# A change to a kernel

A Trainium2 kernel in Tile for eight cores. Each change is traced through the code before it is run; then its result is given, and at the end why.

## The inputs

From the reference program:

~~~python
kernel_name = 'mk_seq_postln_d1_jaxref_r4_f3a9bd'
~~~

The reference program's inputs, by name, type and shape, before any split over the cores:

~~~text
L0_attn_x: bfloat16 [8, 512, 256]
L0_attn_Wqkv: bfloat16 [256, 768]
L0_attn_Wo: bfloat16 [256, 256]
L0_ffn_norm_weight: bfloat16 [256]
L0_ffn_router_w: bfloat16 [8, 256]
L0_ffn_sw1: bfloat16 [256, 1024]
L0_ffn_sb1: bfloat16 [1024]
L0_ffn_sw2: bfloat16 [1024, 256]
L0_ffn_sb2: bfloat16 [256]
L0_ffn_ew1: bfloat16 [8, 256, 1024]
L0_ffn_eb1: bfloat16 [8, 1024]
L0_ffn_ew2: bfloat16 [8, 1024, 256]
L0_ffn_eb2: bfloat16 [8, 256]
~~~

## The kernel

This version passes the check below. Parts that the changes do not touch are left out, as marked.

~~~python
from contextlib import ExitStack
import numpy as np
from concourse import mybir
import concourse.bass as bass
BF = mybir.dt.bfloat16
F32 = mybir.dt.float32
U32 = mybir.dt.uint32
AF = mybir.ActivationFunctionType
OP = mybir.AluOpType
AX = mybir.AxisListType
C = 96
def input_shard_spec():
    return {"L0_attn_x": (("core_a", "core_b", "hbm"), None, None)}
def _consts():
    p = np.arange(128)
    cb = np.zeros((128, 128 * 3 + C + 8), np.float32)
    cb[:, 0:128] = np.eye(128)
    cb[:, 128:256] = p[:, None] < p[None, :]
    cb[:, 256:384] = 1.0
    cb[:, 384:384 + C] = np.arange(1, C + 1)[None]
    cb[:, 384 + C - 1] = -1.0
    cb[:, 384 + C:] = (p[:, None] // 16) == np.arange(8)[None]
    inv = 1.0 / 10000.0 ** (np.arange(0, 16, 2) / 16)
    fr = np.outer(np.arange(512), inv)
    emb = np.concatenate([fr, fr], -1)
    cos = np.cos(emb).T
    sin = np.sin(emb).T.copy()
    sin[:8] *= -1.0
    tab = np.concatenate([np.tile(cos, (8, 1)), np.tile(sin, (8, 1))], 1)
    cf = np.zeros((128, 128 + 8 + 2 + 4 + 48 + 1), np.float32)
    cf[:, 0:128] = np.eye(128)
    cf[:, 128:136] = np.arange(8)[None]
    cf[:, 136] = (p // 16) % 2 == 0
    cf[:, 137] = (p // 16) % 2 == 1
    cf[:, 138:142] = -0.5
    wm = np.zeros((128, 6, 8), np.float32)
    for t in range(4):
        for i in range(2):
            wm[i * 64:(i + 1) * 64, t, 2 * t + i] = 1
    for t in range(2):
        for i in range(4):
            wm[i * 32:(i + 1) * 32 - 1, 4 + t, 4 * t + i] = 1
    cf[:, 142:190] = wm.reshape(128, 48)
    cf[31::32, 190] = 1.0
    return cb, tab, cf
def kernel(tc, ins, outs):
    nc = tc.nc
    import ml_dtypes
# ... lines 49 to 53 left out
    with (
        tc.tile_pool(name="w", bufs=1) as wp,
        tc.tile_pool(name="s", bufs=2) as sp,
    ):
        x_sb = wp.tile([128, 4, 256], BF, name="x_sb")
        nc.sync.dma_start(out=x_sb[:], in_=x[0].rearrange("(a p) d -> p a d", p=128))
        cb = wp.tile([128, 384 + C + 8], BF, name="cb")
        nc.scalar.dma_start(out=cb[:, 0:128], in_=cb_d[:, 0:128])
        wqkv = wp.tile([128, 2, 768], BF, name="wqkv")
        wsrc = ins["L0_attn_Wqkv"].rearrange("(c p) n -> p c n", p=128)
        nc.sync.dma_start(out=wqkv[:, :, 256:512], in_=wsrc[:, :, 256:512])
        nc.scalar.dma_start(out=wqkv[:, :, 0:256], in_=wsrc[:, :, 0:256])
        tab = wp.tile([128, 2, 512], BF, name="tab")
        nc.scalar.dma_start(out=tab[:], in_=tab_d[:].rearrange("p (c n) -> p c n", c=2))
        nc.sync.dma_start(out=wqkv[:, :, 512:768], in_=wsrc[:, :, 512:768])
        cf = wp.tile([128, 191], F32, name="cf")
        nc.sync.dma_start(out=cf[:], in_=cf_d[:])
        nc.sync.dma_start(out=cb[:, 128:], in_=cb_d[:, 128:])
        R = wp.tile([128, 128], BF, name="R")
        nc.gpsimd.memset(R[:], 0.0)
        nc.sync.dma_start(out=R[0:64], in_=ins["L0_ffn_eb1"].rearrange("e (m p) -> (e m) p", p=128))
        nc.sync.dma_start(out=R[64:72], in_=ins["L0_ffn_sb1"].rearrange("(m p) -> m p", p=128))
        nc.sync.dma_start(out=R[72:74], in_=ins["L0_ffn_norm_weight"].rearrange("(m p) -> m p", p=128))
        nc.sync.dma_start(out=R[74:90], in_=ins["L0_ffn_router_w"].rearrange("e (c p) -> (e c) p", p=128))
        wo = wp.tile([128, 2, 256], BF, name="wo")
        nc.sync.dma_start(out=wo[:], in_=ins["L0_attn_Wo"].rearrange("(c p) n -> p c n", p=128))
        sw1 = wp.tile([128, 2, 1024], BF, name="sw1")
        nc.sync.dma_start(out=sw1[:], in_=ins["L0_ffn_sw1"].rearrange("(c p) n -> p c n", p=128))
        w1 = [wp.tile([128, 2, 1024], BF, name=f"w1_{e}") for e in range(8)]
        w2 = [wp.tile([128, 8, 256], BF, name=f"w2_{e}") for e in range(8)]
        for e in range(8):
            nc.sync.dma_start(out=w1[e][:], in_=ins["L0_ffn_ew1"][e].rearrange("(c p) n -> p c n", p=128))
            nc.sync.dma_start(out=w2[e][:], in_=ins["L0_ffn_ew2"][e].rearrange("(c p) n -> p c n", p=128))
        b2 = wp.tile([9, 256], BF, name="b2")
        nc.sync.dma_start(out=b2[0:8], in_=ins["L0_ffn_eb2"][:, :])
        nc.sync.dma_start(out=b2[8:9], in_=ins["L0_ffn_sb2"].rearrange("(o n) -> o n", o=1))
        sw2 = wp.tile([128, 8, 256], BF, name="sw2")
        nc.sync.dma_start(out=sw2[:], in_=ins["L0_ffn_sw2"].rearrange("(c p) n -> p c n", p=128))
        ident = cb[:, 0:128]
        tri = cb[:, 128:256]
        ones = cb[:, 256:384]
        iota1 = cb[:, 384:384 + C]
        identf = cf[:, 0:128]
        iota8 = cf[:, 128:136]
        me = cf[:, 136:137]
        mo = cf[:, 137:138]
        wmask = cf[:, 142:190]
        vcol = cf[:, 190:191]
        V, A, P, T = nc.vector, nc.scalar, nc.gpsimd, nc.tensor
        clk = dict(P=12.4, A=9.0, D=9.2, G=9.4)
        ev = {}
        cols = []
        INF = 1e9
        def rdy(keys):
            return max([ev.get(k, INF) if isinstance(k, (str, tuple)) else k for k in keys] + [0.0])
        def run(e, cost, dep=0.0, key=None):
            s = max(clk[e], dep)
            clk[e] = s + cost
            if key is not None:
                ev[key] = clk[e] + 0.1
            return clk[e] + 0.1
        def mm(out, lhsT, rhs, start=True, stop=True, n=None, cost=None, w=1.0):
            T.matmul(out, lhsT=lhsT, rhs=rhs, start=start, stop=stop)
            n = n or rhs.free_size()
            c = cost if cost is not None else max(0.027, n * 0.000513 + 0.002)
            clk["P"] += c
            cols.append((clk["P"], n * w))
        def tp(out, in_, idn, cost=0.068):
            T.transpose(out, in_, idn)
            clk["P"] += cost
            cols.append((clk["P"], 128))
        def pend():
            return clk["P"] + 0.2
        def pick(ca, cd, dep):
            ta = max(clk["A"], dep) + ca
            td = max(clk["D"], dep) + cd
            return "A" if ta <= td else "D"
        pools = {}
        def S_tile(dt=F32):
            return pools["p"].tile([128, 2, 512 if dt == F32 else 1024], dt, name="S", tag="S", bufs=2)
        ph = dict(m=0, nb=3, b=None)
        mfree = [0.0] * 8
        def bank_ready(k=0):
            return mfree[(ph["m"] + k) % ph["nb"]]
        def bank(dt=F32):
            ph["b"] = ph["m"] % ph["nb"]
            ph["m"] += 1
            return pools["p"].tile([128, 512 if dt == F32 else 1024], dt, name="m", tag="m", bufs=ph["nb"])
        def release(t, b=None):
            mfree[ph["b"] if b is None else b] = t + 0.1
        def all_banks():
            pools["s"].close()
            pools["s"] = ExitStack()
            pools["p"] = pools["s"].enter_context(tc.tile_pool(name="ps2", bufs=1, space=bass.MemoryType.PSUM))
            t = max(mfree[0:3])
            mfree[:] = mfree[0:3] + [clk["A"] + 0.1] * 4 + [clk["D"] + 0.1]
            ph.update(m=0, nb=8)
        def evac(kind, out, in_, n, sc=None, key=None, eng=None):
            d = pend()
            ca, cd = n / 1200 + 0.06, n / 960 + 0.07
            e = eng or pick(ca, cd, d)
            if e == "A":
                if sc is None:
                    A.copy(out, in_)
                else:
                    A.activation(out, in_, AF.Copy, scale=sc)
            elif sc is None:
                V.tensor_copy(out, in_)
            else:
                V.tensor_scalar(out=out, in0=in_, scalar1=sc, scalar2=None, op0=OP.mult)
            return run(e, ca if e == "A" else cd, d, key)
        ET = mybir.EngineType
        with tc.manual_schedule(engines={ET.PE, ET.Activation, ET.DVE, ET.Pool}):
            pools["s"] = ExitStack()
            pools["p"] = pools["s"].enter_context(tc.tile_pool(name="ps", bufs=1, space=bass.MemoryType.PSUM))
            wz = wp.tile([128, 512], BF, name="wz")
# ... lines 170 to 173 left out
            va = wp.tile([128, 4, 16, 17], BF, name="va")
            P.memset(va[:, :, :, 16:17], 1.0)
            def dummy():
                b = bank()
                mm(b[:, 0:512], wz[:, 0:128], wz[:])
                release(clk["P"] - 0.1)
            xT = wp.tile([128, 2, 512], BF, name="xT")
            for c in range(2):
                pt = bank(BF)
                for a in range(4):
                    tp(pt[:, a * 128:(a + 1) * 128], x_sb[:, a, c * 128:(c + 1) * 128], ident, 0.107)
                release(evac("x", xT[:, c, :], pt[:, 0:512], 512, eng="AD"[1 - c]))
            for i in range(3):
                T.matmul(wt[:, i % 2, :], lhsT=wz[:, 0:128], rhs=wz[:], start=True, stop=True)
            clk["P"] += 1.0
            wr = wp.tile([128, 2, 512], BF, name="wr")
            src = wqkv[:, :, 0:512].rearrange("p c (h s f) -> p c h s f", s=2, f=8)
            dst = wr[:].rearrange("p c (h s f) -> p c h s f", s=2, f=8)
# ... lines 192 to 197 left out
            run("D", 0.4)
            run("A", 0.7)
            kT = [wp.tile([128, 512], BF, name=f"kT{g}") for g in range(2)]
            qE = [wp.tile([128, 512], BF, name=f"qE{g}") for g in range(2)]
            qO = [wp.tile([128, 512], BF, name=f"qO{g}") for g in range(2)]
            def rope(dstt, pa, raw, lo, n):
                t1 = sp.tile([128, 512], BF, name="t1", tag="t1", bufs=2)
                t2 = sp.tile([128, 512], BF, name="t2", tag="t2", bufs=2)
                V.tensor_tensor(out=t1[:, :n], in0=pa, in1=tab[:, 0, lo:lo + n], op=OP.mult)
                V.tensor_tensor(out=t2[:, :n], in0=raw, in1=tab[:, 1, lo:lo + n], op=OP.mult)
                V.tensor_tensor(out=dstt, in0=t1[:, :n], in1=t2[:, :n], op=OP.add)
            def proj(o, w, off, lo, n):
                for c in range(2):
                    mm(o, w[:, c, off:off + 128], xT[:, c, lo:lo + n], start=c == 0, stop=c == 1)
            def kproj(g):
# ... lines 213 to 226 left out
                raw = sp.tile([128, 512], BF, name="raw", tag="raw", bufs=3)
                A.copy(raw[:], pr)
                ta = run("A", 0.48, pend())
                rope(kT[g][:], pa, raw[:], 0, 512)
                td = run("D", 1.35, pend(), f"k{g}")
                if g:
                    release(td - 0.8, b1)
                    release(ta, b2)
            def qmask(g, lo, n, e):
                for dstt, msk in ((qE[g], me), (qO[g], mo)):
                    e.tensor_scalar(out=dstt[:, lo:lo + n], in0=qr[g][:, lo:lo + n], scalar1=msk, scalar2=None, op0=OP.mult)
            qr = [wp.tile([128, 512], BF, name=f"qr{g}") for g in range(2)]
            def qfirst(g):
                b = bank()
                proj(b[:, 0:128], wqkv, g * 128, 0, 128)
                proj(b[:, 128:256], wr, g * 128, 0, 128)
                rope(qr[g][:, 0:128], b[:, 0:128], b[:, 128:256], 0, 128)
                release(run("D", 0.6, pend()))
                qmask(g, 0, 128, V)
                run("D", 0.35, 0, f"q{g}_0")
            def qrest(g):
                yield ["bank", "bank2"]
                pa = bank()
                b1 = ph["b"]
                proj(pa[:, 0:384], wqkv, g * 128, 128, 384)
                pr = bank()
                b2 = ph["b"]
                proj(pr[:, 0:384], wr, g * 128, 128, 384)
                raw = sp.tile([128, 512], BF, name="raw", tag="raw", bufs=3)
                release(evac("r", raw[:, 0:384], pr[:, 0:384], 384, eng="A"), b2)
                rope(qr[g][:, 128:512], pa[:, 0:384], raw[:, 0:384], 128, 384)
                td = run("D", 1.1, pend())
                release(td - 0.6, b1)
                qmask(g, 128, 384, P)
                run("G", 2.3, td)
                for q in range(1, 4):
                    ev[f"q{g}_{q}"] = clk["G"] + 0.1
            def vproj():
                for a2 in range(2):
                    yield ["bank"]
                    pv = bank()
                    for j in range(2):
                        a = a2 * 2 + j
                        for c in range(2):
                            mm(pv[:, j * 256:(j + 1) * 256], xT[:, c, a * 128:(a + 1) * 128], wqkv[:, c, 512:768], start=c == 0, stop=c == 1)
                    release(evac("v", va[:, a2 * 2:a2 * 2 + 2, :, 0:16], pv[:].rearrange("p (a h f) -> p a h f", f=16, a=2), 512, key="va", eng="D"))
                    if a2 == 0:
                        ev.pop("va")
            Rt = wp.tile([128, 90], F32, name="Rt")
            ngb = wp.tile([128, 64], BF, name="ngb")
            rw = wp.tile([128, 2, 8], F32, name="rw")
# ... lines 278 to 281 left out
            meanf = wp.tile([128, 128], F32, name="meanf")
            P.memset(meanf[:], 1.0 / 256)
            def small():
# ... lines 285 to 288 left out
                for c in range(2):
                    P.tensor_scalar(out=rw[:, c, :], in0=Rt[:, 74:90].rearrange("p (e c) -> p c e", c=2)[:, c, :], scalar1=nw[:, c:c + 1], scalar2=None, op0=OP.mult)
                yield ["bank", clk["D"] + 1.0]
                pr = bank()
                for c in range(2):
                    mm(pr[:, 0:8], meanf[:], rw[:, c, :], start=c == 0, stop=c == 1, cost=0.3)
                V.tensor_tensor(out=rw[:], in0=rw[:], in1=pr[:, 0:8].unsqueeze(1).to_broadcast([128, 2, 8]), op=OP.subtract)
                release(run("D", 0.15, pend()))
                P.tensor_scalar(out=ngb[:], in0=Rt[:, 0:64], scalar1=-1.0, scalar2=None, op0=OP.mult)
                run("G", 0.5)
            on = [wp.tile([128, 256], BF, name=f"on{q}") for q in range(4)]
            PAIRS = [(g, par, ip) for g in range(2) for par in range(2) for ip in range(2)]
            Ot = {}
            pts = {}
            def emit_S(n):
                q, (g, par, ip) = n // 8, PAIRS[n % 8]
                qq = (qO if par else qE)[g]
                st = S_tile()
                for kt in range(4):
                    for b in range(2):
                        r0 = (2 * ip + b) * 32
                        mm(st[:, b, kt * 128:(kt + 1) * 128], kT[g][r0:r0 + 32, kt * 128:(kt + 1) * 128], qq[r0:r0 + 32, q * 128:(q + 1) * 128], cost=0.027, w=0.25)
                clk["P"] += 0.1
                pt = sp.tile([128, 2, 512], BF, name="pt", tag="pt", bufs=5)
                A.activation(pt[:].rearrange("p a b -> p (a b)"), st[:].rearrange("p a b -> p (a b)"), AF.Exp, scale=0.25)
                t = run("A", 0.905, pend(), f"x{n}")
                pts[n] = pt
            def emit_AV(n):
                pt = pts.pop(n)
                q, (g, par, ip) = n // 8, PAIRS[n % 8]
                if n % 8 == 0:
                    Ot[q] = pools["p"].tile([128, 16, 17], F32, name="O", tag="O", bufs=1)
                O = Ot[q]
                for b in range(2):
                    h = g * 8 + (2 * ip + b) * 2 + par
                    for kt in range(4):
                        mm(O[:, h, :], pt[:, b, kt * 128:(kt + 1) * 128], va[:, kt, h, :], start=kt == 0, stop=kt == 3, cost=0.03)
                if n % 8 == 7:
                    rec = sp.tile([128, 16, 1], F32, name="rec", tag="rec")
                    V.reciprocal(rec[:], O[:, :, 16:17])
                    V.tensor_tensor(out=on[q][:].rearrange("p (h f) -> p h f", f=16), in0=O[:, :, 0:16], in1=rec[:].to_broadcast([128, 16, 16]), op=OP.mult)
                    run("D", 0.63, pend(), f"on{q}")
            st_ = {}
            for hf in range(2):
                st_[hf] = dict(
                    nb=wp.tile([128, 2, 256], BF, name=f"nb{hf}"), x1=wp.tile([128, 2, 256], F32, name=f"x1{hf}"),
                    nTb=wp.tile([128, 2, 256], BF, name=f"nTb{hf}"), cmb=wp.tile([128, 2, 9], BF, name=f"cmb{hf}"),
                    msk=wp.tile([128, 2, 8], BF, name=f"msk{hf}"), G=wp.tile([128, 2, 768], BF, name=f"G{hf}"),
                    cmbT=wp.tile([9, 256], BF, name=f"cmbT{hf}"), hs=wp.tile([128, 8, 256], BF, name=f"hs{hf}"),
                    mine=wp.tile([128, 2, 256], BF, name=f"mine{hf}"),
                )
                P.memset(st_[hf]["cmb"][:, :, 8:9], 1.0)
            def ln_stats(src, tag):
                st6 = sp.tile([128, 6], F32, name="st6" + tag, tag="st6" + tag)
                mv = sp.tile([128, 2], F32, name="mv" + tag, tag="mv" + tag)
                V.bn_stats(st6[:], src)
                V.bn_aggr(mv[:], st6[:])
                return mv
            def rsqrt(out, in_):
                P.tensor_tensor(out=out, in0=in_, in1=cf[:, 138:139], op=OP.pow)
            def chain(q):
                hf, tt = q // 2, q % 2
                s = st_[hf]
                yield [f"on{q}", "bank"]
                onT = sp.tile([128, 2, 128], BF, name="onT", tag="onT")
# ... lines 354 to 356 left out
                t = evac("o", onT[:].rearrange("p a b -> p (a b)"), pt[:, 0:256], 256)
                release(t)
                yield [t, "bank"]
                pw = bank()
                for c in range(2):
                    mm(pw[:, 0:256], onT[:, c, :], wo[:, c, :], start=c == 0, stop=c == 1)
                r = sp.tile([128, 256], F32, name="r", tag="r")
                V.tensor_tensor(out=r[:], in0=pw[:, 0:256], in1=x_sb[:, q, :], op=OP.add)
                t = run("D", 0.34, pend())
                release(t)
                yield [t, "bank"]
                pt = bank()
                for c in range(2):
                    tp(pt[:, c * 128:(c + 1) * 128], r[:, c * 128:(c + 1) * 128], identf, 0.2)
                rT = sp.tile([128, 2, 128], F32, name="rT", tag="rT")
                tn = evac("r", rT[:].rearrange("p a b -> p (a b)"), pt[:, 0:256], 256)
                release(tn)
                mv = ln_stats(r[:], "a")
                ve = sp.tile([128, 2], F32, name="ve", tag="ve")
                V.tensor_scalar(out=ve[:, 0:1], in0=mv[:, 1:2], scalar1=1e-5, scalar2=None, op0=OP.add)
                V.scalar_tensor_tensor(out=ve[:, 1:2], in0=ve[:, 0:1], scalar=1e-8, in1=mv[:, 1:2], op0=OP.mult, op1=OP.add)
                rs = sp.tile([128, 2], F32, name="rs", tag="rs")
                rsqrt(rs[:, 1:2], ve[:, 1:2])
                rsqrt(rs[:, 0:1], ve[:, 0:1])
                t = run("D", 1.1)
                run("G", 0.5, t, f"rs{q}")
                run("G", 0.5)
                yield [tn, "bank"]
                pl = bank()
                for c in range(2):
                    mm(pl[:, 0:8], rT[:, c, :], rw[:, c, :], start=c == 0, stop=c == 1, cost=0.45)
                vm = sp.tile([128, 8], F32, name="vm", tag="vm")
                vi = sp.tile([128, 8], U32, name="vi", tag="vi")
                lg = sp.tile([128, 8], F32, name="lg", tag="lg")
                vif = sp.tile([128, 2], F32, name="vif", tag="vif")
                m1 = sp.tile([128, 8], F32, name="m1", tag="m1")
                V.tensor_copy(lg[:], pl[:, 0:8])
                release(run("D", 0.15, pend()))
                V.max(vm[:], lg[:])
                V.max_index(vi[:], vm[:], lg[:])
                V.tensor_copy(vif[:], vi[:, 0:2])
                V.tensor_scalar(out=m1[:], in0=iota8, scalar1=vif[:, 0:1], scalar2=None, op0=OP.is_equal)
                V.scalar_tensor_tensor(out=s["msk"][:, tt, :], in0=iota8, scalar=vif[:, 1:2], in1=m1[:], op0=OP.is_equal, op1=OP.add)
                tm = run("D", 1.1)
                yield ["np", f"rs{q}", tm - 1.0]
                V.tensor_scalar(out=s["nb"][:, tt, :], in0=r[:], scalar1=mv[:, 0:1], scalar2=rs[:, 1:2], op0=OP.subtract, op1=OP.mult)
                run("D", 0.33, ev[f"rs{q}"], f"nb{q}")
                P.tensor_scalar(out=s["x1"][:, tt, :], in0=r[:], scalar1=mv[:, 0:1], scalar2=rs[:, 0:1], op0=OP.subtract, op1=OP.mult)
                run("G", 1.2, 0, f"x1{q}")
                pb = sp.tile([128, 8], F32, name="pb", tag="pb")
                nrs = sp.tile([128, 1], F32, name="nrs", tag="nrs")
                V.tensor_scalar(out=nrs[:], in0=rs[:, 1:2], scalar1=-1.0, scalar2=None, op0=OP.mult)
                A.activation(pb[:], lg[:], AF.Exp, scale=nrs[:])
                te = run("A", 0.1, run("D", 0.1))
                yield [tm, "bank"]
                pc = bank()
                if tt:
                    mm(pc[:, 0:8], ones, s["msk"][:, 0, :], start=True, stop=False)
                mm(pc[:, 0:8], tri, s["msk"][:, tt, :], start=not tt, stop=True)
                pos = sp.tile([128, 8], F32, name="pos", tag="pos")
                V.scalar_tensor_tensor(out=pos[:], in0=pc[:, 0:8], scalar=1.0, in1=s["msk"][:, tt, :], op0=OP.add, op1=OP.mult)
# ... lines 418 to 438 left out
                        V.tensor_scalar(out=s["nTb"][:, c, tt * 128:(tt + 1) * 128], in0=pt[:, c * 128:(c + 1) * 128], scalar1=nw[:, c:c + 1], scalar2=None, op0=OP.mult)
                release(run(e, 0.5 if e == "A" else 0.42, pend(), f"nTb{q}"))
                yield ["np", te]
                den = sp.tile([128, 1], F32, name="den", tag="den")
# ... lines 443 to 446 left out
                V.reciprocal(den[:], den[:])
                V.scalar_tensor_tensor(out=s["cmb"][:, tt, 0:8], in0=pb[:], scalar=den[:], in1=s["msk"][:, tt, :], op0=OP.mult, op1=OP.mult)
                t = run("D", 1.15, te)
                P.tensor_copy(Gv[:, :, 31], s["cmb"][:, tt, 0:8])
                run("G", 0.2, t, f"cm{q}")
                yield [t, "bank"]
                pt = bank(BF)
                tp(pt[0:9, 0:128], s["cmb"][:, tt, :], ident)
                release(evac("c", s["cmbT"][:, tt * 128:(tt + 1) * 128], pt[0:9, 0:128], 128, key=f"ct{q}"))
            def shared(hf, lo, n, qs):
                s = st_[hf]
                per = 512 // n
                for m0 in range(0, 8, per):
                    yield [f"nTb{q}" for q in qs] + ["bank", 24.0]
                    b = bank()
                    for j in range(per):
                        for c in range(2):
                            mm(b[:, j * n:(j + 1) * n], sw1[:, c, (m0 + j) * 128:(m0 + j + 1) * 128], s["nTb"][:, c, lo:lo + n], start=c == 0, stop=c == 1)
                    ca, cd = per * (n / 1200 + 0.06), per * (n / 960 + 0.07)
                    e = pick(ca, cd, pend())
                    for j in range(per):
                        o, i, bi = s["hs"][:, m0 + j, lo:lo + n], b[:, j * n:(j + 1) * n], sb1T[:, m0 + j:m0 + j + 1]
                        if e == "A":
                            A.activation(o, i, AF.Relu, bias=bi)
                        else:
                            V.tensor_scalar(out=o, in0=i, scalar1=bi, scalar2=0.0, op0=OP.add, op1=OP.max)
                    release(run(e, ca if e == "A" else cd, pend(), f"hs{hf}_{lo}"))
            def moe_gather(hf):
                s = st_[hf]
                qs = (2 * hf, 2 * hf + 1)
                XT = sp.tile([128, 2, 8, C], BF, name="XT", tag="XT")
                s["XT"] = XT
                for lo, wd, o in ((0, 64, 0), (64, 32, 512)):
                    for c in range(2):
                        yield [f"G{q}" for q in qs] + [f"nb{q}" for q in qs] + ["bank"] + ([f"cm{q}" for q in qs] if lo else [])
                        pg = bank()
                        for tt in range(2):
                            mm(pg[:, 0:8 * wd], s["nb"][:, tt, c * 128:(c + 1) * 128], s["G"][:, tt, o:o + 8 * wd], start=tt == 0, stop=tt == 1)
                        release(evac("g", XT[:, c, :, lo:lo + wd], pg[:, 0:8 * wd].rearrange("p (e s) -> p e s", s=wd), 8 * wd, nw[:, c:c + 1], key=f"XT{hf}_{lo}_{c}"))
            def moe_ffn1(hf):
# ... lines 487 to 489 left out
                for e in range(8):
                    h = sp.tile([128, 8, C], BF, name="hT", tag="hT", bufs=8)
# ... lines 492 to 510 left out
            def moe_aux(hf):
                s = st_[hf]
                qs = (2 * hf, 2 * hf + 1)
                ST = sp.tile([128, 6, 256], BF, name="ST", tag="ST")
                ws = sp.tile([128, 6], F32, name="ws", tag="ws")
                wt8 = sp.tile([128, 6, 8], F32, name="wt8", tag="wt8")
                s["ST"], s["ws"] = ST, ws
                yield [f"G{q}" for q in qs] + [f"cm{q}" for q in qs] + ["bank"]
                pws = bank()
                for t6 in range(6):
                    for tt in range(2):
                        mm(pws[:, t6 * 8:t6 * 8 + 8], s["G"][:, tt, t6 * 128:(t6 + 1) * 128], s["cmb"][:, tt, 0:8], start=tt == 0, stop=tt == 1, cost=0.03)
                V.tensor_tensor(out=wt8[:].rearrange("p a b -> p (a b)"), in0=pws[:, 0:48], in1=wmask, op=OP.mult)
                release(run("D", 0.13, pend()))
                V.tensor_reduce(ws[:], wt8[:], axis=AX.X, op=OP.add)
                V.tensor_scalar(out=ws[:, 4:6], in0=ws[:, 4:6], scalar1=vcol, scalar2=None, op0=OP.add)
                run("D", 0.5, 0, f"ws{hf}")
                for lo, hi in ((0, 4), (4, 6)):
                    yield ["bank"]
# ... lines 530 to 535 left out
            def moe_ffn2(hf):
                s = st_[hf]
                ysb = sp.tile([128, 6, 256], BF, name="ysb", tag="ysb")
                s["ysb"] = ysb
                for t6 in (0, 1, 4, 2, 3, 5):
                    es, lo, w = ((2 * t6, 2 * t6 + 1), 0, 64) if t6 < 4 else (tuple(range(4 * (t6 - 4), 4 * (t6 - 4) + 4)), 64, 32)
                    for i, e in enumerate(es):
                        pass
                    yield [f"h{hf}_{e}_{m}" for e in es for m in (0, 4)] + [f"ws{hf}", "bank"] + [24.1 + 3.2 * e for e in es]
                    py = bank()
                    for m in range(8):
                        for i, e in enumerate(es):
                            mm(py[i * w:(i + 1) * w, 0:256], s["hT"][e][:, m, lo:lo + w], w2[e][:, m, :], start=m == 0, stop=m == 7, cost=0.133 / len(es) + 0.004)
                    release(evac("y", ysb[:, t6, :], py[:, 0:256], 256, s["ws"][:, t6:t6 + 1], key=f"y{hf}_{t6}"))
            def moe_out(hf, tt):
                s = st_[hf]
                q = 2 * hf + tt
                ks = [f"hs{hf}_{tt * 128}"] if hf == 0 else ["hs1_0"]
                yield [f"y{hf}_{t}" for t in range(6)] + ks + [f"ST{hf}_0", f"ST{hf}_4", f"x1{q}", f"ct{q}", "bank", 50.0]
                o = bank()[:, 0:256]
                bk = ph["b"]
                sl = slice(tt * 128, (tt + 1) * 128)
                for m in range(8):
                    mm(o, s["hs"][:, m, sl], sw2[:, m, :], start=m == 0, stop=False)
                mm(o, s["cmbT"][:, sl], b2[:], start=False, stop=False)
                for t6 in range(6):
                    mm(o, s["ST"][:, t6, sl], s["ysb"][:, t6, :], start=False, stop=t6 == 5)
                z = sp.tile([128, 256], F32, name="z", tag="z")
                V.tensor_tensor(out=z[:], in0=o, in1=s["x1"][:, tt, :], op=OP.add)
                release(run("D", 0.34, pend()), bk)
                mv = ln_stats(z[:], "z")
                rs = sp.tile([128, 1], F32, name="rz", tag="rz")
                V.tensor_scalar(out=rs[:], in0=mv[:, 1:2], scalar1=1e-5, scalar2=None, op0=OP.add)
                rsqrt(rs[:], rs[:])
                run("G", 0.5, run("D", 0.9), f"rz{q}")
                yield ["np", f"rz{q}"]
                V.tensor_scalar(out=s["mine"][:, tt, :], in0=z[:], scalar1=mv[:, 0:1], scalar2=rs[:], op0=OP.subtract, op1=OP.mult)
                run("D", 0.33, ev[f"rz{q}"], f"mine{q}")
                if tt == 1:
                    send(hf)
            def send(hf):
                s = st_[hf]
                every = [wp.tile([128, 8, 256], BF, name=f"every{hf}_{tt}") for tt in range(2)]
                with tc.collective(replica_groups=[list(range(8))], shared_outs=[e[:] for e in every], sems=2) as cc:
                    for tt in range(2):
                        cc.remote_dma_broadcast_einops(every[tt][:], s["mine"][:, tt, :], remote_sem=cc.sems[tt], repeat="R p f -> S p R f")
                    for tt in range(2):
                        cc.wait_inc(cc.sems[tt], 16, acquire=[every[tt][:]])
                        q = 2 * hf + tt
                        nc.sync.dma_start(out=outs[0][:, q * 128:(q + 1) * 128, :].rearrange("r p d -> p r d"), in_=every[tt][:])
            tasks = []
            def add(pri, gen):
                try:
                    w = next(gen)
                except StopIteration:
                    return
                tasks.append([pri, gen, w])
                tasks.sort(key=lambda t: t[0])
            def advance(t):
                try:
                    t[2] = next(t[1])
                except StopIteration:
                    tasks.remove(t)
            def wait_of(w):
                r = 0.0
                for k in w:
                    if k == "bank":
                        r = max(r, bank_ready())
                    elif k == "bank2":
                        r = max(r, bank_ready(1))
                    elif k != "np":
                        r = max(r, rdy([k]))
                return r
# ... lines 609 to 615 left out
            def first1():
                yield ["bank"]
                qfirst(1)
# ... lines 619 to 642 left out
            while tasks or nA < 32:
                t = clk["P"]
                hit = True
                while hit:
                    hit = False
                    for tk in list(tasks):
                        if "np" in tk[2] and wait_of(tk[2]) <= t + 0.1:
                            advance(tk)
                            hit = True
                cand = []
                if nS < 32:
                    g = PAIRS[nS % 8][0]
                    cand.append((rdy([f"k{g}", f"q{g}_{nS // 8}", f"x{nS - 2}"]) - 0.1, "S"))
                if nA < nS:
                    w = [f"x{nA}", "va"] + ([f"on{nA // 8 - 1}"] if nA % 8 == 0 and nA else [])
                    cand.append((rdy(w), "AV"))
                for tk in tasks:
                    if "np" not in tk[2]:
                        cand.append((wait_of(tk[2]), tk))
                nps = [wait_of(tk[2]) for tk in tasks if "np" in tk[2]]
                if not cand and not nps:
                    break
                ok = [c for c in cand if c[0] <= t + 0.03]
                if not ok:
                    tn = min([c[0] for c in cand] + nps)
                    assert tn < INF, [tk[2] for tk in tasks]
                    w = sum(c for (tt_, c) in cols if tt_ > t - 3.4)
                    if tn - t > 0.2 and w < 5200 and nA < 32 and bank_ready() <= t:
                        dummy()
                    else:
                        clk["P"] = max(tn, t + 0.02)
                    continue
                c = ok[0][1]
                if c == "S":
                    emit_S(nS)
                    nS += 1
                elif c == "AV":
                    emit_AV(nA)
                    nA += 1
                    if nA == 32:
                        all_banks()
# ... lines 684 to 687 left out
~~~

## The check

Each version is built for the chip and then run in the instruction-level simulator with its race detector on. The run must end, and the outputs must be finite and agree with the reference within bounds. A version can fail by a data race, a semaphore race, a deadlock, NaN or inf, wrong values, a read of memory that it has not written, or a refusal by the build. The simulator fills memory that was never written with NaN and refuses most reads of bytes that still belong to an earlier tile. Tile gives a tile its slot at its first write; tiles of one tag take their slots in the order in which the code first writes them, while other ready work may be reordered; a deadlock over slots is found when the kernel is built. The race detector takes semaphore waits and drains, with what follows from them, as order. Queue order serves between TensorE's matmuls and transposes, except in the row-tile case below; on another engine it does not order a compute instruction's write after an earlier compute instruction's read, whatever the distance. It also counts as data races, when nothing orders them, two engines on one PSUM bank and 32-partition quadrant, reads included; two matmuls from different row tiles of one tiling mode into one bank and quadrant; and two Pool instructions in which different Q7 cores both read or both write the same 16 partitions, the cores being counted from each operand's start partition. A wait on an engine's compute instruction covers its earlier compute instructions. Most reads of SBUF or PSUM bytes last written under another tensor's name are refused, padding included.

## Change 1, to the kernel above

~~~diff
--- before.py
+++ after.py
@@ -27,7 +27,7 @@
     sin = np.sin(emb).T.copy()
     sin[:8] *= -1.0
     tab = np.concatenate([np.tile(cos, (8, 1)), np.tile(sin, (8, 1))], 1)
-    cf = np.zeros((128, 128 + 8 + 2 + 4 + 48 + 1), np.float32)
+    cf = np.zeros((128, 195), np.float32)
     cf[:, 0:128] = np.eye(128)
     cf[:, 128:136] = np.arange(8)[None]
     cf[:, 136] = (p // 16) % 2 == 0
@@ -42,6 +42,7 @@
             wm[i * 32:(i + 1) * 32 - 1, 4 + t, 4 * t + i] = 1
     cf[:, 142:190] = wm.reshape(128, 48)
     cf[31::32, 190] = 1.0
+    cf[:, 191:195] = (p[:, None] // 16) % 4 == np.arange(4)[None]
     return cb, tab, cf
 def kernel(tc, ins, outs):
     nc = tc.nc
@@ -66,7 +67,7 @@
         tab = wp.tile([128, 2, 512], BF, name="tab")
         nc.scalar.dma_start(out=tab[:], in_=tab_d[:].rearrange("p (c n) -> p c n", c=2))
         nc.sync.dma_start(out=wqkv[:, :, 512:768], in_=wsrc[:, :, 512:768])
-        cf = wp.tile([128, 191], F32, name="cf")
+        cf = wp.tile([128, 195], F32, name="cf")
         nc.sync.dma_start(out=cf[:], in_=cf_d[:])
         nc.sync.dma_start(out=cb[:, 128:], in_=cb_d[:, 128:])
         R = wp.tile([128, 128], BF, name="R")
@@ -84,9 +85,12 @@
         for e in range(8):
             nc.sync.dma_start(out=w1[e][:], in_=ins["L0_ffn_ew1"][e].rearrange("(c p) n -> p c n", p=128))
             nc.sync.dma_start(out=w2[e][:], in_=ins["L0_ffn_ew2"][e].rearrange("(c p) n -> p c n", p=128))
-        b2 = wp.tile([9, 256], BF, name="b2")
-        nc.sync.dma_start(out=b2[0:8], in_=ins["L0_ffn_eb2"][:, :])
-        nc.sync.dma_start(out=b2[8:9], in_=ins["L0_ffn_sb2"].rearrange("(o n) -> o n", o=1))
+        yb = wp.tile([128, 2, 256], BF, name="yb")
+        nc.gpsimd.memset(yb[:], 0.0)
+        for i in range(4):
+            nc.sync.dma_start(out=yb[32 * i + 31:32 * i + 32], in_=ins["L0_ffn_eb2"][i::4, :].rearrange("(o t) n -> o t n", o=1))
+        sbb = wp.tile([128, 256], BF, name="sbb")
+        nc.sync.dma_start(out=sbb[:], in_=ins["L0_ffn_sb2"].rearrange("(o n) -> o n", o=1).to_broadcast([128, 256]))
         sw2 = wp.tile([128, 8, 256], BF, name="sw2")
         nc.sync.dma_start(out=sw2[:], in_=ins["L0_ffn_sw2"].rearrange("(c p) n -> p c n", p=128))
         ident = cb[:, 0:128]
@@ -95,14 +99,11 @@
         iota1 = cb[:, 384:384 + C]
         identf = cf[:, 0:128]
         iota8 = cf[:, 128:136]
-        me = cf[:, 136:137]
-        mo = cf[:, 137:138]
         wmask = cf[:, 142:190]
         vcol = cf[:, 190:191]
         V, A, P, T = nc.vector, nc.scalar, nc.gpsimd, nc.tensor
-        clk = dict(P=12.4, A=9.0, D=9.2, G=9.4)
+        clk = dict(P=12.6, A=9.0, D=9.2, G=9.4)
         ev = {}
-        cols = []
         INF = 1e9
         def rdy(keys):
             return max([ev.get(k, INF) if isinstance(k, (str, tuple)) else k for k in keys] + [0.0])
@@ -112,16 +113,24 @@
             if key is not None:
                 ev[key] = clk[e] + 0.1
             return clk[e] + 0.1
-        def mm(out, lhsT, rhs, start=True, stop=True, n=None, cost=None, w=1.0):
+        TICK = 3.41333
+        tick = {2: 2000, 3: 4000}
+        def rate():
+            k = int(clk["P"] / TICK)
+            if tick.get(k - 1, 0) < 3060:
+                return 0.000833
+            return 0.000513 if tick.get(k - 2, 0) >= 3060 else 0.000417
+        def count(c, n):
+            clk["P"] += c
+            k = int(clk["P"] / TICK)
+            tick[k] = tick.get(k, 0) + n
+        def mm(out, lhsT, rhs, start=True, stop=True, n=None, par=1, w=1.0, lo=0.027):
             T.matmul(out, lhsT=lhsT, rhs=rhs, start=start, stop=stop)
             n = n or rhs.free_size()
-            c = cost if cost is not None else max(0.027, n * 0.000513 + 0.002)
-            clk["P"] += c
-            cols.append((clk["P"], n * w))
-        def tp(out, in_, idn, cost=0.068):
+            count(max(lo, n * rate() / par + 0.001), n * w)
+        def tp(out, in_, idn, k=1):
             T.transpose(out, in_, idn)
-            clk["P"] += cost
-            cols.append((clk["P"], 128))
+            count(k * (128 * rate() + 0.001), 128)
         def pend():
             return clk["P"] + 0.2
         def pick(ca, cd, dep):
@@ -181,11 +190,11 @@
             for c in range(2):
                 pt = bank(BF)
                 for a in range(4):
-                    tp(pt[:, a * 128:(a + 1) * 128], x_sb[:, a, c * 128:(c + 1) * 128], ident, 0.107)
+                    tp(pt[:, a * 128:(a + 1) * 128], x_sb[:, a, c * 128:(c + 1) * 128], ident)
                 release(evac("x", xT[:, c, :], pt[:, 0:512], 512, eng="AD"[1 - c]))
             for i in range(3):
                 T.matmul(wt[:, i % 2, :], lhsT=wz[:, 0:128], rhs=wz[:], start=True, stop=True)
-            clk["P"] += 1.0
+            count(1.0, 1536)
             wr = wp.tile([128, 2, 512], BF, name="wr")
             src = wqkv[:, :, 0:512].rearrange("p c (h s f) -> p c h s f", s=2, f=8)
             dst = wr[:].rearrange("p c (h s f) -> p c h s f", s=2, f=8)
@@ -198,8 +207,7 @@
             run("D", 0.4)
             run("A", 0.7)
             kT = [wp.tile([128, 512], BF, name=f"kT{g}") for g in range(2)]
-            qE = [wp.tile([128, 512], BF, name=f"qE{g}") for g in range(2)]
-            qO = [wp.tile([128, 512], BF, name=f"qO{g}") for g in range(2)]
+            q4 = [[wp.tile([128, 512], BF, name=f"q4_{g}{j}") for j in range(4)] for g in range(2)]
             def rope(dstt, pa, raw, lo, n):
                 t1 = sp.tile([128, 512], BF, name="t1", tag="t1", bufs=2)
                 t2 = sp.tile([128, 512], BF, name="t2", tag="t2", bufs=2)
@@ -233,8 +241,8 @@
                     release(td - 0.8, b1)
                     release(ta, b2)
             def qmask(g, lo, n, e):
-                for dstt, msk in ((qE[g], me), (qO[g], mo)):
-                    e.tensor_scalar(out=dstt[:, lo:lo + n], in0=qr[g][:, lo:lo + n], scalar1=msk, scalar2=None, op0=OP.mult)
+                for j in range(4):
+                    e.tensor_scalar(out=q4[g][j][:, lo:lo + n], in0=qr[g][:, lo:lo + n], scalar1=cf[:, 191 + j:192 + j], scalar2=None, op0=OP.mult)
             qr = [wp.tile([128, 512], BF, name=f"qr{g}") for g in range(2)]
             def qfirst(g):
                 b = bank()
@@ -243,7 +251,7 @@
                 rope(qr[g][:, 0:128], b[:, 0:128], b[:, 128:256], 0, 128)
                 release(run("D", 0.6, pend()))
                 qmask(g, 0, 128, V)
-                run("D", 0.35, 0, f"q{g}_0")
+                run("D", 0.6, 0, f"q{g}_0")
             def qrest(g):
                 yield ["bank", "bank2"]
                 pa = bank()
@@ -257,10 +265,10 @@
                 rope(qr[g][:, 128:512], pa[:, 0:384], raw[:, 0:384], 128, 384)
                 td = run("D", 1.1, pend())
                 release(td - 0.6, b1)
-                qmask(g, 128, 384, P)
-                run("G", 2.3, td)
+                qmask(g, 128, 384, V)
+                run("D", 0.9)
                 for q in range(1, 4):
-                    ev[f"q{g}_{q}"] = clk["G"] + 0.1
+                    ev[f"q{g}_{q}"] = clk["D"] + 0.1
             def vproj():
                 for a2 in range(2):
                     yield ["bank"]
@@ -291,23 +299,22 @@
                 yield ["bank", clk["D"] + 1.0]
                 pr = bank()
                 for c in range(2):
-                    mm(pr[:, 0:8], meanf[:], rw[:, c, :], start=c == 0, stop=c == 1, cost=0.3)
+                    mm(pr[:, 0:8], meanf[:], rw[:, c, :], start=c == 0, stop=c == 1, n=512)
                 V.tensor_tensor(out=rw[:], in0=rw[:], in1=pr[:, 0:8].unsqueeze(1).to_broadcast([128, 2, 8]), op=OP.subtract)
                 release(run("D", 0.15, pend()))
                 P.tensor_scalar(out=ngb[:], in0=Rt[:, 0:64], scalar1=-1.0, scalar2=None, op0=OP.mult)
                 run("G", 0.5)
             on = [wp.tile([128, 256], BF, name=f"on{q}") for q in range(4)]
-            PAIRS = [(g, par, ip) for g in range(2) for par in range(2) for ip in range(2)]
+            PAIRS = [(g, j) for g in range(2) for j in range(4)]
             Ot = {}
             pts = {}
             def emit_S(n):
-                q, (g, par, ip) = n // 8, PAIRS[n % 8]
-                qq = (qO if par else qE)[g]
+                q, (g, j) = n // 8, PAIRS[n % 8]
                 st = S_tile()
                 for kt in range(4):
                     for b in range(2):
-                        r0 = (2 * ip + b) * 32
-                        mm(st[:, b, kt * 128:(kt + 1) * 128], kT[g][r0:r0 + 32, kt * 128:(kt + 1) * 128], qq[r0:r0 + 32, q * 128:(q + 1) * 128], cost=0.027, w=0.25)
+                        r = slice(b * 64, (b + 1) * 64)
+                        mm(st[:, b, kt * 128:(kt + 1) * 128], kT[g][r, kt * 128:(kt + 1) * 128], q4[g][j][r, q * 128:(q + 1) * 128], par=2, w=0.5)
                 clk["P"] += 0.1
                 pt = sp.tile([128, 2, 512], BF, name="pt", tag="pt", bufs=5)
                 A.activation(pt[:].rearrange("p a b -> p (a b)"), st[:].rearrange("p a b -> p (a b)"), AF.Exp, scale=0.25)
@@ -315,14 +322,15 @@
                 pts[n] = pt
             def emit_AV(n):
                 pt = pts.pop(n)
-                q, (g, par, ip) = n // 8, PAIRS[n % 8]
+                q, (g, j) = n // 8, PAIRS[n % 8]
                 if n % 8 == 0:
                     Ot[q] = pools["p"].tile([128, 16, 17], F32, name="O", tag="O", bufs=1)
                 O = Ot[q]
                 for b in range(2):
-                    h = g * 8 + (2 * ip + b) * 2 + par
+                    h = g * 8 + b * 4 + j
                     for kt in range(4):
-                        mm(O[:, h, :], pt[:, b, kt * 128:(kt + 1) * 128], va[:, kt, h, :], start=kt == 0, stop=kt == 3, cost=0.03)
+                        mm(O[:, h, :], pt[:, b, kt * 128:(kt + 1) * 128], va[:, kt, h, :], start=kt == 0, stop=kt == 3)
+                clk["P"] += 0.1
                 if n % 8 == 7:
                     rec = sp.tile([128, 16, 1], F32, name="rec", tag="rec")
                     V.reciprocal(rec[:], O[:, :, 16:17])
@@ -332,15 +340,14 @@
             for hf in range(2):
                 st_[hf] = dict(
                     nb=wp.tile([128, 2, 256], BF, name=f"nb{hf}"), x1=wp.tile([128, 2, 256], F32, name=f"x1{hf}"),
-                    nTb=wp.tile([128, 2, 256], BF, name=f"nTb{hf}"), cmb=wp.tile([128, 2, 9], BF, name=f"cmb{hf}"),
+                    nTb=wp.tile([128, 2, 256], BF, name=f"nTb{hf}"), cmb=wp.tile([128, 2, 8], BF, name=f"cmb{hf}"),
                     msk=wp.tile([128, 2, 8], BF, name=f"msk{hf}"), G=wp.tile([128, 2, 768], BF, name=f"G{hf}"),
-                    cmbT=wp.tile([9, 256], BF, name=f"cmbT{hf}"), hs=wp.tile([128, 8, 256], BF, name=f"hs{hf}"),
+                    hs=wp.tile([128, 8, 256], BF, name=f"hs{hf}"),
                     mine=wp.tile([128, 2, 256], BF, name=f"mine{hf}"),
                 )
-                P.memset(st_[hf]["cmb"][:, :, 8:9], 1.0)
             def ln_stats(src, tag):
                 st6 = sp.tile([128, 6], F32, name="st6" + tag, tag="st6" + tag)
-                mv = sp.tile([128, 2], F32, name="mv" + tag, tag="mv" + tag)
+                mv = sp.tile([128, 2], F32, name="mv" + tag, tag="mv" + tag, bufs=3)
                 V.bn_stats(st6[:], src)
                 V.bn_aggr(mv[:], st6[:])
                 return mv
@@ -360,14 +367,14 @@
                 pw = bank()
                 for c in range(2):
                     mm(pw[:, 0:256], onT[:, c, :], wo[:, c, :], start=c == 0, stop=c == 1)
-                r = sp.tile([128, 256], F32, name="r", tag="r")
+                r = sp.tile([128, 256], F32, name="r", tag="r", bufs=3)
                 V.tensor_tensor(out=r[:], in0=pw[:, 0:256], in1=x_sb[:, q, :], op=OP.add)
                 t = run("D", 0.34, pend())
                 release(t)
                 yield [t, "bank"]
                 pt = bank()
                 for c in range(2):
-                    tp(pt[:, c * 128:(c + 1) * 128], r[:, c * 128:(c + 1) * 128], identf, 0.2)
+                    tp(pt[:, c * 128:(c + 1) * 128], r[:, c * 128:(c + 1) * 128], identf, 2)
                 rT = sp.tile([128, 2, 128], F32, name="rT", tag="rT")
                 tn = evac("r", rT[:].rearrange("p a b -> p (a b)"), pt[:, 0:256], 256)
                 release(tn)
@@ -375,7 +382,7 @@
                 ve = sp.tile([128, 2], F32, name="ve", tag="ve")
                 V.tensor_scalar(out=ve[:, 0:1], in0=mv[:, 1:2], scalar1=1e-5, scalar2=None, op0=OP.add)
                 V.scalar_tensor_tensor(out=ve[:, 1:2], in0=ve[:, 0:1], scalar=1e-8, in1=mv[:, 1:2], op0=OP.mult, op1=OP.add)
-                rs = sp.tile([128, 2], F32, name="rs", tag="rs")
+                rs = sp.tile([128, 2], F32, name="rs", tag="rs", bufs=3)
                 rsqrt(rs[:, 1:2], ve[:, 1:2])
                 rsqrt(rs[:, 0:1], ve[:, 0:1])
                 t = run("D", 1.1)
@@ -384,10 +391,10 @@
                 yield [tn, "bank"]
                 pl = bank()
                 for c in range(2):
-                    mm(pl[:, 0:8], rT[:, c, :], rw[:, c, :], start=c == 0, stop=c == 1, cost=0.45)
-                vm = sp.tile([128, 8], F32, name="vm", tag="vm")
+                    mm(pl[:, 0:8], rT[:, c, :], rw[:, c, :], start=c == 0, stop=c == 1, n=512)
+                vm = sp.tile([128, 8], F32, name="vm", tag="vm", bufs=3)
                 vi = sp.tile([128, 8], U32, name="vi", tag="vi")
-                lg = sp.tile([128, 8], F32, name="lg", tag="lg")
+                lg = sp.tile([128, 8], F32, name="lg", tag="lg", bufs=3)
                 vif = sp.tile([128, 2], F32, name="vif", tag="vif")
                 m1 = sp.tile([128, 8], F32, name="m1", tag="m1")
                 V.tensor_copy(lg[:], pl[:, 0:8])
@@ -402,8 +409,9 @@
                 V.tensor_scalar(out=s["nb"][:, tt, :], in0=r[:], scalar1=mv[:, 0:1], scalar2=rs[:, 1:2], op0=OP.subtract, op1=OP.mult)
                 run("D", 0.33, ev[f"rs{q}"], f"nb{q}")
                 P.tensor_scalar(out=s["x1"][:, tt, :], in0=r[:], scalar1=mv[:, 0:1], scalar2=rs[:, 0:1], op0=OP.subtract, op1=OP.mult)
-                run("G", 1.2, 0, f"x1{q}")
-                pb = sp.tile([128, 8], F32, name="pb", tag="pb")
+                P.tensor_tensor(out=s["x1"][:, tt, :], in0=s["x1"][:, tt, :], in1=sbb[:], op=OP.add)
+                run("G", 1.9, 0, f"x1{q}")
+                pb = sp.tile([128, 8], F32, name="pb", tag="pb", bufs=3)
                 nrs = sp.tile([128, 1], F32, name="nrs", tag="nrs")
                 V.tensor_scalar(out=nrs[:], in0=rs[:, 1:2], scalar1=-1.0, scalar2=None, op0=OP.mult)
                 A.activation(pb[:], lg[:], AF.Exp, scale=nrs[:])
@@ -449,10 +457,6 @@
                 t = run("D", 1.15, te)
                 P.tensor_copy(Gv[:, :, 31], s["cmb"][:, tt, 0:8])
                 run("G", 0.2, t, f"cm{q}")
-                yield [t, "bank"]
-                pt = bank(BF)
-                tp(pt[0:9, 0:128], s["cmb"][:, tt, :], ident)
-                release(evac("c", s["cmbT"][:, tt * 128:(tt + 1) * 128], pt[0:9, 0:128], 128, key=f"ct{q}"))
             def shared(hf, lo, n, qs):
                 s = st_[hf]
                 per = 512 // n
@@ -519,7 +523,7 @@
                 pws = bank()
                 for t6 in range(6):
                     for tt in range(2):
-                        mm(pws[:, t6 * 8:t6 * 8 + 8], s["G"][:, tt, t6 * 128:(t6 + 1) * 128], s["cmb"][:, tt, 0:8], start=tt == 0, stop=tt == 1, cost=0.03)
+                        mm(pws[:, t6 * 8:t6 * 8 + 8], s["G"][:, tt, t6 * 128:(t6 + 1) * 128], s["cmb"][:, tt, 0:8], start=tt == 0, stop=tt == 1)
                 V.tensor_tensor(out=wt8[:].rearrange("p a b -> p (a b)"), in0=pws[:, 0:48], in1=wmask, op=OP.mult)
                 release(run("D", 0.13, pend()))
                 V.tensor_reduce(ws[:], wt8[:], axis=AX.X, op=OP.add)
@@ -545,19 +549,22 @@
                     py = bank()
                     for m in range(8):
                         for i, e in enumerate(es):
-                            mm(py[i * w:(i + 1) * w, 0:256], s["hT"][e][:, m, lo:lo + w], w2[e][:, m, :], start=m == 0, stop=m == 7, cost=0.133 / len(es) + 0.004)
-                    release(evac("y", ysb[:, t6, :], py[:, 0:256], 256, s["ws"][:, t6:t6 + 1], key=f"y{hf}_{t6}"))
+                            mm(py[i * w:(i + 1) * w, 0:256], s["hT"][e][:, m, lo:lo + w], w2[e][:, m, :], start=m == 0, stop=m == 7, par=len(es))
+                    if t6 < 4:
+                        release(evac("y", ysb[:, t6, :], py[:, 0:256], 256, s["ws"][:, t6:t6 + 1], key=f"y{hf}_{t6}"))
+                    else:
+                        V.scalar_tensor_tensor(out=ysb[:, t6, :], in0=py[:, 0:256], scalar=s["ws"][:, t6:t6 + 1], in1=yb[:, t6 - 4, :], op0=OP.mult, op1=OP.add)
+                        release(run("D", 0.34, pend(), f"y{hf}_{t6}"))
             def moe_out(hf, tt):
                 s = st_[hf]
                 q = 2 * hf + tt
                 ks = [f"hs{hf}_{tt * 128}"] if hf == 0 else ["hs1_0"]
-                yield [f"y{hf}_{t}" for t in range(6)] + ks + [f"ST{hf}_0", f"ST{hf}_4", f"x1{q}", f"ct{q}", "bank", 50.0]
+                yield [f"y{hf}_{t}" for t in range(6)] + ks + [f"ST{hf}_0", f"ST{hf}_4", f"x1{q}", "bank", 50.0]
                 o = bank()[:, 0:256]
                 bk = ph["b"]
                 sl = slice(tt * 128, (tt + 1) * 128)
                 for m in range(8):
                     mm(o, s["hs"][:, m, sl], sw2[:, m, :], start=m == 0, stop=False)
-                mm(o, s["cmbT"][:, sl], b2[:], start=False, stop=False)
                 for t6 in range(6):
                     mm(o, s["ST"][:, t6, sl], s["ysb"][:, t6, :], start=False, stop=t6 == 5)
                 z = sp.tile([128, 256], F32, name="z", tag="z")
@@ -666,13 +673,24 @@
                 if not ok:
                     tn = min([c[0] for c in cand] + nps)
                     assert tn < INF, [tk[2] for tk in tasks]
-                    w = sum(c for (tt_, c) in cols if tt_ > t - 3.4)
-                    if tn - t > 0.2 and w < 5200 and nA < 32 and bank_ready() <= t:
+                    if tn - t > 0.15 and nA < 32 and bank_ready() <= t:
                         dummy()
                     else:
                         clk["P"] = max(tn, t + 0.02)
                     continue
+                k = int(t / TICK)
+                need = (3100 - tick.get(k, 0)) * rate()
+                left = (k + 1) * TICK - t
+                tsk = [c[1] for c in ok if not isinstance(c[1], str)]
                 c = ok[0][1]
+                if tsk and tsk[0][0] < 20:
+                    c = tsk[0]
+                elif nA < 32 and 0 < need and need > left - 0.9 and need < left + 0.3:
+                    if tsk:
+                        c = tsk[0]
+                    elif bank_ready() <= t:
+                        dummy()
+                        continue
                 if c == "S":
                     emit_S(nS)
                     nS += 1
~~~

### Trace

1. Hunks in order.
 - `cf` goes from 191 to 195 columns; 191..194 hold four masks; the `cf` tile follows.
 - `b2` goes; `yb` [128,2,256] and `sbb` [128,256] come.
 - `me`, `mo`, `cols` go; the host-side clock is rewritten (`rate`, `count`, `tick`); `mm` loses `cost`, `tp` takes `k`.
 - `qE`/`qO` become `q4[g][j]`; `qmask` runs four products, always on Vector.
 - `PAIRS` becomes (g, j); score matmuls contract 64 rows; the head formula changes.
 - `cmb` shrinks to 8 columns; `cmbT` and its transpose go.
 - Tags `mv*`, `r`, `rs`, `vm`, `lg`, `pb` get three slots.
 - `x1` gets a second Pool instruction adding `sbb`.
 - `moe_ffn2` evacuates t6 = 4, 5 with a fused multiply-add of `yb`.
 - `moe_out` loses the `ct` wait and the bias matmul.
 - The host loop prefers low-numbered tasks and emits dummies to fill a window.

2. Masks against heads. Partition p holds head p//16 of its group. Mask j is 1 where (p//16)%4 == j. In rows 0..63 (b=0) that leaves local head j, in rows 64..127 (b=1) local head 4+j. `h = g * 8 + b * 4 + j` says the same. First trip n=0: g=0, j=0, heads 0 and 4. Trip n=13: q=1, index 5, (1,1), heads 9 and 13. Last n=31: q=3, (1,3), heads 11 and 15. Over eight pairs every one of 16 heads appears once. The other three heads in the 64-row contraction are multiplied by zeros in `q4`, and K is finite, so the score is exact.

3. Do the row tiles collide? `st` is [128,2,512] fp32, 4 KiB, two whole banks. `st[:, b, ...]` puts b=0 (rows 0..63) in one bank and b=1 (rows 64..127) in the other, for all kt. The Trainium skill's PSUM page forbids different row tiles in one bank at once; here each bank sees one row tile. When the slot returns at n+2, bank b again meets row tile b, after the Exp read. Closed by the index `b` shared by `r` and `st`. Every score matmul is a complete group, so a later `start` clearing bits costs nothing.

4. PSUM space: S 2 slots × 2 banks, m 3, O 1 (16·17·4 = 1088 B): eight banks, unchanged.

5. Who writes `q4` before use? `qfirst` writes columns 0..127 of all four j on Vector; `qrest` writes 128..511. `emit_S` waits for `q{g}_{q}`, set after those emissions, so the writes precede the reads in trace order. Operands are bf16 with an fp32 [128,1] scalar, all starting at partition 0: legal, same quadrant. `cf` columns 191..194 arrive by the full `cf` DMA.

6. The expert bias. Row 31 of each 32-row block of t6 = 4, 5 is a special slot: `wmask` leaves it out, `vcol` puts 1.0 there, and `Gv[:, :, 31]` holds the combine weight. So `ST` carries the weight of expert 4*(t6-4)+i on row 32i+31. `yb[32 * i + 31]` takes `eb2[i::4]`, rows i and i+4, into t=0 and 1. For i=0: experts 0, 4; i=3: experts 3, 7. With `yb[:, t6 - 4, :]` the experts agree. The product adds weight × eb2, which `cmbT` × `b2[0:8]` formerly gave. All other rows of `yb` are zero from the memset, which precedes the DMAs and covers both halves. How the special slot of `hT` is filled lies in left-out lines of `moe_ffn1`; the added term does not depend on it.

7. Is the fused evacuation legal? `in0` is PSUM, `in1` SBUF bf16, the scalar an SBUF fp32 pointer: one PSUM input, within the Vector limit. All 128 partitions of `py` are written, four experts × 32 rows. The `y` key is set on D, and `release` follows with the bank still current, since no other `bank()` comes between.

8. The shared bias. `cmb` column 8 was 1.0, times `sb2`; now `x1` gains `sbb`, the broadcast of `sb2` over 128 partitions, and `z` adds `x1` once per q. Same sum, and in fp32. The source access repeats with step 0, which the skill's DMA page allows for a source; the DRAM inputs were already loaded uncast into bf16 `b2`, so no cast arises on the sync queue.

9. The new Pool pair: `tensor_scalar` writes `x1`, then `tensor_tensor` reads and rewrites it in place. Same partitions, same start, so each Q7 core touches its own 16; Tile traces the read-after-write and the wait. No PSUM operand. `sbb` arrives late behind `w1` and `w2` on the queue, so Pool may stall, but none of those loads waits for Pool work beyond the early memsets. A stall, not a cycle.

10. Removed wait: `ct{q}` was set only in the removed block and used only in `moe_out`'s list; both go. The chain's last yield is now `["np", te]`, after which the generator stops and `advance` removes it. In `moe_out` the group still has `start=m == 0` and `stop=t6 == 5`.

11. Space, in bytes per partition. Loads and constants 85,468; `wz`..`qr` 19,584; `Rt`..`on` 3,112; `st_` 24,704; `every` 16,384: 149,252. The rotating pool: t1, t2 4096; raw 3072; pt 10,240; rec 128; onT 1024; r 3072; rT 2048; XT 6144; hT 12,288; ST, ysb 12,288; z 2048; wt8 384: 56,832. Total 206,084, plus about 1,500 for small tags: some 207,600 against about 208 KiB. It fits, provided the left-out lines declare only small tiles.

12. Could the new emission order deadlock? These four engines run in written order, so a slot's reader that stands on its engine behind work that waits for that slot would cycle. S(n) waits for modelled `x{n-2}`, so its slot's Exp is already written. `pt` has five slots: Exp(n) needs AV(n-5). A hang needs S to run well ahead of AV. Tasks below 20 now go before both S and AV, but S still costs 0.36 to 0.54 and AV about 0.32 against an Exp period of 0.905, so AV finds room. A block of tasks delays S too, after which at most two S precede an AV.

13. Chain tags: long-lived `r`, `mv`, `rs`, `vm`, `lg`, `pb` now have three slots; `onT`, `rT`, `ve`, `vi` live one or two segments. Chain q+2 cannot start before `on{q+2}`, about 14 µs after `on{q}`. Extra slots widen the margin. The `hT` order of half 1 against half 0 rests partly on left-out `moe_ffn1` lines.

14. Host loop: `dummy(); continue` advances `clk["P"]` by a positive cost; dummies stop at nA = 32. `tick`, `rate`, `count` are defined before their calls. Printed uses of `cost=`, `cols`, `me`, `mo` are all gone.

15. Weighing: no certain fault appears. What remains is a possible slot cycle from the reordered emission, then space. The riskiest new access is the row-tiled score write, closed by `st[:, b, ...]` pairing each bank with one row tile. The forecast is a pass.

Verdict before the run: it passes the check (chance of passing: 79 in 100).

### Result

The version deadlocked.

~~~text
concourse.bass_interp.DeadlockException: Deadlock detected!
Tile pt_827 (needed by I-828, InstActivation from kernel.py::320) is waiting for a slot of tag 'pt' (without tag= or offset=, a tile's tag is its name) of pool 's' (bufs=5); all of that tag's slots are held by pt_687, pt_712, pt_739, pt_759, pt_805.
Tile S_866 (needed by I-867, InstMatmult from kernel.py::128) is waiting for a slot of tag 'S' (without tag= or offset=, a tile's tag is its name) of pool 'ps' (bufs=2); all of that tag's slots are held by S_818, S_842.
If the tiles on a line above must be live at the same time, raise bufs= for their tag or give some of them another tag.
Core 0, ins I-838, InstActivation from kernel.py::474 deadlocked waiting for instruction I-828, InstActivation from kernel.py::320 to start in instruction I-838
Core 0, ins I-839, InstActivation from kernel.py::474 deadlocked waiting for instruction I-838, InstActivation from kernel.py::474 to start in instruction I-839
Core 0, ins I-840, InstActivation from kernel.py::474 deadlocked waiting for instruction I-839, InstActivation from kernel.py::474 to start in instruction I-840
Core 0, ins I-852, InstActivation from kernel.py::320 deadlocked waiting for instruction I-828, InstActivation from kernel.py::320 to start in instruction I-852
Core 0, ins I-852, InstActivation from kernel.py::320 deadlocked waiting for instruction I-841, InstActivation from kernel.py::474 to start in instruction I-852
Core 0, ins I-868, InstMatmult from kernel.py::128 deadlocked waiting for instruction I-867, InstMatm
~~~

## Trying a fix

Tag `pt` has five slots, held by pt_687 to pt_805, so the Exp I-828 waits for the oldest tile's AV. S_866 waits for S_818, whose reader is that Exp, and S_842, whose reader I-852 queues behind it on Activation. The AV stands behind I-867 on the tensor queue: a cycle. The numbers between I-828 and I-867 leave room for S_842 and two task blocks, no AV. `cand` lists S before AV and S tests only the modelled `x{n-2}`; the change's `c = tsk[0]` choices put tasks ahead of both, and meanwhile S becomes ready again. Step 12 named the limit but trusted modelled costs. The message is cut after I-868. A repair must allow S(n) only once AV(n-5) is written; more slots would only move the limit.

~~~diff
--- before.py
+++ after.py
@@ -658,5 +658,5 @@
                             hit = True
                 cand = []
-                if nS < 32:
+                if nS < 32 and nS < nA + 5:
                     g = PAIRS[nS % 8][0]
                     cand.append((rdy([f"k{g}", f"q{g}_{nS // 8}", f"x{nS - 2}"]) - 0.1, "S"))
~~~

With `nS < nA + 5`, each Exp in the loop finds AV(n-5) already written, and S(n) still follows Exp(n-2), so both slot waits point backwards. A blocked S leaves AV as a candidate; its only outside need is `va`, which a task supplies. No space changes. The order of later tasks shifts, so a cycle over `hT` between the halves, resting partly on left-out lines, is the main remaining risk; values look sound. Chance of passing: 83 in 100.

The patched version passed the check.

The run confirms that bounding the lead clears the deadlock and that nothing hidden failed; no chip ran it. The patch cures the fault, giving up longer score leads. "S tests only the modelled `x{n-2}`" is false: `rdy([f"k{g}", f"q{g}_{nS // 8}", f"x{nS - 2}"])` tests three keys. "Must" is too strong: AV(n-5) directly after S(n) would also close no cycle. The `hT` risk rested partly on left-out lines.

## Why change 1 failed

The rule comes from the code: engines under `manual_schedule` run in written order, so a slot's releasing reader may not stand behind work that waits for that slot. Before change 1 no printed line bounded `nS - nA` either; `c = ok[0][1]` over S, AV, then tasks protected these lines, since a ready AV went before any task in `cand`. That was a habit of the costs, not a bound.

On a chip. The build stops while the instructions are being ordered, so no program exists and nothing reaches a chip.

The trace in hindsight. Step 12 asked the right question and closed it wrongly: "AV finds room" and "at most two S precede an AV". The instruction numbers refute the second: S_818, S_842 and S_866 follow one another with no AV between them. The step weighed S and AV against one Exp period, took tasks as one isolated block, and left out the `need` branch, which can also put a task before S and AV. By the printed costs S is 0.32 to 0.53 (the step's 0.36 is too high at the fast rate) and AV 0.316, so a period of 0.905 leaves roughly 0.05 to 0.27 for tasks. If preferred tasks take more than that in each period, the next S can be ready before AV is reached and then goes first. This can repeat, so AV can fall back one pair each time. The step wrote "Exp(n) needs AV(n-5)" yet looked for no line that enforces it; `if nS < 32:` has no such term, and the patched version adds one. Step 15 kept the slot cycle as merely possible.

To carry over. When a change reorders host-side emission for engines that run in written order, look for a printed condition that bounds how far the producer of a rotating tag runs ahead of its consumer, and compare it with `bufs`. Average costs that leave room for the consumer are no such bound when other work is chosen before it.
